# Sparse spike-coded top-2 mixture-of-experts feed-forward with residual add

A Trainium2 kernel in raw Bass, and a series of changes to it. Each change is traced through the code, then its result is given.

The kernel turns 2048 tokens into spikes, compacts the active tokens into 256 slots, routes each slot to two of eight experts, and adds the expert output to `x`. The PE counts and places (slot, expert) pairs and their spike events. DVE builds one-hot maps and row indices from those counts, Pool gathers the needed `w1` rows, and ACT applies the Gelu between `hidden(d)` and `project(d)`, with two experts sharing each d of D = 4. PSUM banks are reused from stage to stage, for instance bank 4 for `place_ps` and then for `HID[1][0]`. Counting semaphores order the engines, and on DVE the `vec` count, raised by `link` and `loose`, orders dependent steps. A count of satisfied conditions in `verdict` decides whether a general path recomputes everything.

## The inputs

The reference program's inputs, by name, type and shape:

~~~text
x: float32 [32, 64, 256]
cond_1024: float32 [32, 256]
L0_ffn_router_w: float32 [8, 256]
L0_ffn_w1: float32 [8, 256, 1024]
L0_ffn_w2: float32 [8, 1024, 256]
~~~

## The kernel

This version passes the check below. Parts that the changes do not touch are left out, as marked.

~~~python
from contextlib import ExitStack
import concourse.bass as bass
import numpy as np
from concourse import mybir
F32 = mybir.dt.float32
F32R = mybir.dt.float32r
BF16 = mybir.dt.bfloat16
I32 = mybir.dt.int32
U32 = mybir.dt.uint32
ALU = mybir.AluOpType
ACT = mybir.ActivationFunctionType
AX_X = mybir.AxisListType.X
P = 128
DT = np.float32(0.001)
SPIKE = float(np.float32(1.0) / DT)
TOP_K = 2
CAP_FACTOR = 1.25
HALF_ULP = 2.0 ** -25
RUN_MAX = 0.49
FAR = 4096.0
def adaln_ffn_kernel(nc, x, cond, router_w, w1, w2, out):
    B, T, H = x.shape
    E, _, FFN = w1.shape
    N = B * T
    TILES = N // P
    BPT = P // T
    KC = H // P
    FC = FFN // P
    CH = FC // 2
    CAP = max(1, int(CAP_FACTOR * N / E * TOP_K))
    ST = 2
    SLOTS = ST * P
    PAIRS = P
    HALF = PAIRS // 2
    EVENTS = P
    JM = 8
    D = E // 2
    JE = 3
    LANES = EVENTS + JE - 1
    MI = 3
    X_MAX = RUN_MAX / (T * float(DT)) - 0.05
    PARTS = ((0, 10), (10, TILES))
    WARM_START = 8
    WARM = (3, 3, 3, 3)
    POOL_TILES = 1
    XG = TILES // 2
    GW = 2 * H
# ... lines 48 to 52 left out
    with ExitStack() as ctx:
        def sb(name, shape, dt=F32):
            return ctx.enter_context(nc.sbuf_tensor(name, shape, dt))
        def psum(name, shape, dt=F32):
            return ctx.enter_context(nc.psum_tensor(name, shape, dt))
        def sem(name):
            return ctx.enter_context(nc.semaphore(name))
# ... lines 60 to 89 left out
        RING = 4
# ... lines 91 to 93 left out
        XW = H + 4
# ... lines 95 to 125 left out
        gate1 = sb("gate1", [P, ST])
        gate2 = sb("gate2", [P, ST])
        gates_a = sb("gates_a", [P, ST, E])
        gates_b = sb("gates_b", [P, ST, E])
        gates = sb("gates", [P, ST, E])
        gates_r = sb("gates_r", [P, ST, E])
        PI = 4
        pair_info = sb("pair_info", [P, ST, PI, E], BF16)
        has = sb("has", [P, ST, JE])
        off_has = sb("off_has", [P, ST, E, JE])
        ev_info = sb("ev_info", [P, ST, E, JE, MI], BF16)
        ev_lane = sb("ev_lane", [P, ST, E, LANES], BF16)
        spare_theta = spare_sb[:, :, :].rearrange("p j c -> p (j c)")
        ev_pair = sb("ev_pair", [P, D, PAIRS])
        map_got = sb("map_got", [P, D, MI])
        pair_map = sb("pair_map", [P, ST, E, HALF], BF16)
        w1_index = sb("w1_index", [P, D], I32)
        w1_got = sb("w1_got", [P, D, FFN])
        w2_sb = sb("w2_sb", [P, E, FC, H])
        hT = spare_theta[:, 0:2 * FC * PAIRS].rearrange(
            "p (d f n) -> p d f n", d=2, f=FC)
        y = rate[:, 0, :, :]
        pairs = sb("pairs", [PAIRS, D, PI])
        pair_a = sb("pair_a", [PAIRS, D])
        pair_gate = sb("pair_gate", [PAIRS, D])
        to_out = sb("to_out", [PAIRS, D, SLOTS])
        ffn_out = floors[:, 0:2, :, :].rearrange("p a b c -> p (a b c)").bitcast(F32).rearrange(
            "p (t c) -> p t c", t=ST)
        out_index = sb("out_index", [P, ST], I32)
        far_index = sb("far_index", [P, 1], I32)
        x_rows = sb("x_rows", [P, ST, H])
        NV = 1 + 1 + ST + 1 + 2 * ST * E
        faults = sb("faults", [P, NV])
        fine = sb("fine", [P, NV])
        fine_sum = sb("fine_sum", [P, 1])
        fine_all = sb("fine_all", [1, 1])
        verdict = sb("verdict", [1, 1], I32)
        warm = sb("warm", [P, 3])
        carry_f = sb("carry_f", [P, 1])
        gs_i = sb("gs_i", [P, KC, B], I32)
# ... lines 166 to 183 left out
        GQ = 4
        NQ = TILES // GQ
        V = 28
# ... lines 187 to 236 left out
        exps = sem("exps")
        chose = sem("chose")
        ranked = sem("ranked")
        routes = sem("routes")
        placed = sem("placed")
        maps_set = sem("maps_set")
        info_set2 = sem("info_set2")
        mapped = sem("mapped")
        map_out = sem("map_out")
        combined = sem("combined")
        out_set = sem("out_set")
        rows_clear = sem("rows_clear")
        index_set = sem("index_set")
        rows_in = sem("rows_in")
        y_ready = sem("y_ready")
        pairs_mapped = sem("pairs_mapped")
        few_in = sem("few_in")
        indexed = sem("indexed")
        pair_mm = sem("pair_mm")
        paired = sem("paired")
        w1_in = [sem(f"w1_in{i}") for i in range(D)]
        h_ready = sem("h_ready")
        h_done = sem("h_done")
        y_set = sem("y_set")
        added = sem("added")
        summed_up = sem("summed_up")
        verdict_mm = sem("verdict_mm")
        verdict_set = sem("verdict_set")
        warm_set = sem("warm_set")
        warmed = sem("warmed")
        turned = sem("turned")
        turned_out = sem("turned_out")
        gx_in = sem("gx_in")
        g_vec = sem("g_vec")
        g_rates = sem("g_rates")
        g_cums = sem("g_cums")
        g_xts = sem("g_xts")
        g_logits = sem("g_logits")
        g_max = sem("g_max")
        g_exps = sem("g_exps")
# ... lines 277 to 280 left out
        h_mm = sem("h_mm")
        h_act = sem("h_act")
        y_mm = sem("y_mm")
        y_add = sem("y_add")
        out_done = sem("out_done")
        CUM = [bank[i] for i in (0, 1, 2, 6)]
        DIF = [bank[3 + i] for i in range(3)]
        within_ps = bank[7][:, 32:32 + TILES]
        total_ps_s = bank[7][:, 64:64 + TILES]
        slotsT_ps = [bank[k][:, 0:SLOTS] for k in range(KC)]
        info_ps = bank[6][:, 32:32 + ST * 3].rearrange("p (t i) -> p t i", t=ST)
        keyed_ps = [bank[2 + t][:, 0:H] for t in range(ST)]
        logit_s = bank[4][:, 0:ST * E].rearrange("p (t e) -> p t e", t=ST)
        rank_ps_s = bank[5][:, 0:ST * 2 * E].rearrange("p (t e) -> p t e", t=ST)
        place_ps = bank[4][:, 64:64 + ST * 2 * E].rearrange("p (t e) -> p t e", t=ST)
        pair_ps = bank[0][:, 32:32 + PI * D].rearrange("p (d i) -> p d i", d=D)
        verdict_ps = bank[6][0:1, 0:1]
        MAP = [bank[i][:, 0:MI] for i in (0, 1, 6, 7)]
        OUT = [bank[t][:, 0:H] for t in range(ST)]
        HID = [[bank[2], bank[3]], [bank[4], bank[5]]]
        Y = [bank[6][:, 0:H], bank[7][:, 0:H]]
        csum = bank[0][:, 0:KC * P].rearrange("p (k n) -> p k n", k=KC)
        logit = bank[1][:, 0:E]
        rank_ps = bank[2][:, 0:TOP_K * E]
        total_ps = bank[3][:, 0:TOP_K * E]
        block = ctx.enter_context(nc.Block())
        @block.sync
        def _(sp):
            sp.dma_start(cond3[0:B, :], cond).then_inc(small_in, 16)
            for g in range(XG):
                sp.dma_start(x_sb[:, 2 * g:2 * g + 2, :], x_tiles[:, 2 * g:2 * g + 2, :]).then_inc(x_in[g], 16)
            for e in range(E):
                if e == E // 2:
                    for d in range(D):
                        sp.wait_ge(w1_in[d], 16)
                sp.dma_start(w2_sb[:, e, :, :], w2[e].rearrange("(f p) c -> p f c", p=P)).then_inc(w2_in[e], 16)
                if e == E // 2 - 1:
                    for g in range(XG):
                        sp.wait_ge(x_in[g], 16)
                    sp.dma_start(out_tiles, x_sb[:, :, :]).then_inc(copied, 16)
            sp.wait_ge(copied, 16)
            sp.wait_ge(verdict_set, 1)
            with sp.If(sp.value_load(verdict[0:1, 0:1]) != P * NV):
                sp.wait_ge(added, 16 * ST)
                with sp.Fori(0, TILES) as j:
                    sp.wait_ge(g_rates, j + 1)
                    sp.dma_start(g_x[:, :], x_tiles[:, bass.ds(j, 1), :].rearrange("p a c -> p (a c)")).then_inc(gx_in, 16)
                with sp.Fori(0, E // 2) as pair:
                    for side in range(2):
                        e = pair * 2 + side
                        sp.wait_ge(y_mm, pair * (2 * NQ) + 1)
                        sp.dma_start(g_w1[:, side, :, :], w1[bass.ds(e, 1), :, :].rearrange("e (k p) f -> p (e k) f", p=P)).then_inc(w_in[side], 16)
                        sp.dma_start(g_w2[:, side, :, :], w2[bass.ds(e, 1), :, :].rearrange("e (k p) c -> p (e k) c", p=P)).then_inc(w_in[side], 16)
                sp.wait_ge(y_add, E * NQ * GQ + 1)
                sp.dma_start(out_tiles, g_acc[:, :, :]).then_inc(out_done, 16)
                sp.wait_ge(out_done, 16)
            sp.wait_ge(added, 16 * ST)
        @block.gpsimd
        def _(pool):
# ... lines 340 to 365 left out
            def numbers(out, pattern, base=0, step=0):
                return g.iota(out, pattern, base=base, channel_multiplier=step,
                              allow_small_or_imprecise_dtypes=True)
            g.memset(odd_from[:, :], 0.0).then_inc(consts, 1)
            numbers(slot1[:, :], [[1, SLOTS]], 1).then_inc(slot1_set, 1)
            numbers(spikes[:, :, H], [[0, TILES]], step=1).then_inc(masks, 1)
            numbers(spikes[:, :, H + 1], [[1, TILES]]).then_inc(masks, 1)
            g.memset(carry[:, :], 1.0).then_inc(masks, 1)
            g.memset(x_bound[:, :], -X_MAX).then_inc(masks, 1)
            g.memset(before[:, 0:1], 0.0).then_inc(masks, 1)
            numbers(lane_no[:, :], [[1, LANES]], 1 - JE).then_inc(masks, 1)
            numbers(eight[:, :], [[1, JM]]).then_inc(masks, 1)
            numbers(part[:, :], [[0, 1]], step=1).then_inc(masks, 1)
            numbers(far_index[:, :], [[0, 1]], N).then_inc(far_set, 1)
            numbers(slot_no[:, :], [[P, ST]], step=1).then_inc(masks, 1)
            numbers(desc[:, :], [[-1, E]], E).then_inc(masks, 1)
            g.memset(first_two[:, :], 0.0).then_inc(consts, 1)
# ... lines 383 to 385 left out
            pool.wait_ge(consts, 11)
            g.memset(odd_from[:, 1:E:2], HALF / P).then_inc(masks, 1)
            g.memset(first_two[:, 0:1], 1.0).then_inc(masks, 1)
            g.memset(first_two[:, E + 1:E + 2], 1.0).then_inc(masks, 1)
# ... lines 390 to 403 left out
            for j in range(TILES - POOL_TILES, TILES):
                g.tensor_scalar(to_slot[:, j, :], slot1[:, :], slot_of[:, j:j + 1], None, ALU.is_equal).then_inc(slotted2, 1)
            def gather(d):
                if d < 2:
                    pool.wait_ge(cleared, 2)
                else:
                    pool.wait_ge(far_clear, 2)
                pool.wait_ge(indexed, d + 1)
                g.indirect_dma_start(
                    out=w1_got[:, d, :], out_offset=None, in_=w1_rows[:, :],
                    in_offset=bass.IndirectOffsetOnAxis(ap=w1_index[:, d:d + 1], axis=0),
                    bounds_check=E * H - 1, oob_is_err=False, compute_op=ALU.bypass).then_inc(w1_in[d], 16)
# ... lines 416 to 420 left out
            for t in range(ST):
                g.indirect_dma_start(
                    out=x_rows[:, t, :], out_offset=None, in_=x_in_rows[:, :],
                    in_offset=bass.IndirectOffsetOnAxis(ap=out_index[:, t:t + 1], axis=0),
                    bounds_check=N - 1, oob_is_err=False, compute_op=ALU.bypass).then_inc(rows_in, 16)
            pool.wait_ge(copied, 16)
            for t in range(ST):
                pool.wait_ge(out_set, t + 1)
# ... lines 429 to 433 left out
        MASKS = 24
        @block.tensor
        def _(pe):
            def keep_warm(n):
                for _ in range(n):
                    nc.tensor.matmul(bank[2][:, 0:4 * P], ones_b[:, :],
                                     ones_b[:, :].unsqueeze(1).to_broadcast([P, 4, P]), start=True, stop=True)
# ... lines 441 to 457 left out
            def difference(g):
                pe.wait_ge(floored, g + 1)
                if g == 2:
                    pe.wait_ge(router_out, 1)
                if g >= 3:
                    pe.wait_ge(counted, 2 * (g - 2))
                nc.tensor.matmul(DIF[g % 3][:, 0:GW], step_seq[:, :],
                                 floors[:, g % RING, :, :].rearrange("p j c -> p (j c)"),
                                 start=True, stop=True).then_inc(diffs, 1)
            def count_active(part):
                lo, hi = PARTS[part]
                pe.wait_ge(act_set, part + 1)
                pe.wait_ge(masks, MASKS)
                nc.tensor.matmul(within_ps[:, lo:hi], cum_tile[:, :], active[:, lo:hi], start=True, stop=True)
                nc.tensor.matmul(total_ps_s[:, lo:hi], ones_b[:, :], active[:, lo:hi], start=True, stop=True).then_inc(prefixed, 1)
            pe.wait_ge(ones_set, 1)
            keep_warm(WARM_START)
# ... lines 475 to 486 left out
            def compact_tile(j):
                if j < TILES - POOL_TILES:
                    pe.wait_ge(slotted, j + 1)
                else:
                    pe.wait_ge(slotted2, j + 1 - (TILES - POOL_TILES))
                for k in range(KC):
                    mm = nc.tensor.matmul(slotsT_ps[k], spikes[:, j, k * P:(k + 1) * P], to_slot[:, j, :],
                                          start=(j == 0), stop=(j == TILES - 1))
                return mm
# ... lines 496 to 503 left out
            def take_info(t):
                for j in range(TILES):
                    mm = nc.tensor.matmul(info_ps[:, t, :], to_slot[:, j, t * P:(t + 1) * P], spikes[:, j, H:H + 3],
                                          start=(j == 0), stop=(j == TILES - 1))
                mm.then_inc(informed, 1)
# ... lines 509 to 522 left out
            def count_slots(dst, src):
                for t in range(ST):
                    mm = nc.tensor.matmul(dst[:, t, :], cum_tile[:, :], src[:, t, :], start=True, stop=(t == 0))
                    for before_t in range(t):
                        mm = nc.tensor.matmul(dst[:, t, :], ones_b[:, :], src[:, before_t, :],
                                              start=False, stop=(before_t == t - 1))
                return mm
# ... lines 530 to 538 left out
                    nc.tensor.matmul(place_ps[:, t, E + 1::2], ones_b[:, :], routed[:, u, E::2],
                                     start=False, stop=False, skip_group_check=True)
                mm = nc.tensor.matmul(place_ps[:, t, :], cum_tile[:, :], routed[:, t, :], start=False, stop=True)
            mm.then_inc(placed, 1)
            def make_map(d):
                n = 0
                for e in (2 * d, 2 * d + 1):
                    pe.wait_ge(maps_set, e + 1)
                    for t in range(ST):
                        for i in range(JE):
                            at = JE - 1 - i
                            mm = nc.tensor.matmul(MAP[d], ev_lane[:, t, e, at:at + EVENTS], ev_info[:, t, e, i, :],
                                                  start=(n == 0), stop=(n == 2 * ST * JE - 1))
                            n += 1
                mm.then_inc(mapped, 1)
            def take_pairs():
                pe.wait_ge(info_set2, 1)
                pe.wait_ge(pairs_mapped, E)
                for d in range(D):
                    for side in range(2):
                        at = slice(side * HALF, (side + 1) * HALF)
                        for t in range(ST):
                            mm = nc.tensor.matmul(pair_ps[at, d, :], pair_map[:, t, 2 * d + side, :], pair_info[:, t, :, 2 * d + side],
                                                  start=(t == 0), stop=(t == ST - 1))
                mm.then_inc(pair_mm, 1)
            def hidden(d):
                pe.wait_ge(w1_in[d], 16)
                pe.wait_ge(map_out, d + 1)
                for half in range(2):
                    if d >= 2:
                        pe.wait_ge(h_done, 2 * (d - 2) + half + 1)
                    for i in range(CH):
                        f = half * CH + i
                        mm = nc.tensor.matmul(HID[d % 2][half][:, i * PAIRS:(i + 1) * PAIRS],
                                              w1_got[:, d, f * P:(f + 1) * P], ev_pair[:, d, :], start=True, stop=True)
                    mm.then_inc(h_ready, 1)
            def project(d):
                pe.wait_ge(map_out, D)
                if d >= 2:
                    pe.wait_ge(y_set, d - 1)
                for f in range(FC):
                    if f % CH == 0:
                        pe.wait_ge(h_done, 2 * d + f // CH + 1)
                    for side in range(2):
                        if f == 0:
                            pe.wait_ge(w2_in[2 * d + side], 16)
                        at = slice(side * HALF, (side + 1) * HALF)
                        mm = nc.tensor.matmul(Y[d % 2][at, :], hT[:, d % 2, f, at], w2_sb[:, 2 * d + side, f, :],
                                              start=(f == 0), stop=(f == FC - 1))
                mm.then_inc(y_ready, 1)
            def combine(d):
                pe.wait_ge(paired, d + 1)
                pe.wait_ge(y_set, d + 1)
                for t in range(ST):
                    nc.tensor.matmul(OUT[t], to_out[:, d, t * P:(t + 1) * P], y[:, d % 2, :],
                                     start=(d == 0), stop=(d == D - 1)).then_inc(combined, 1)
            for d in range(D):
                make_map(d)
                keep_warm(WARM[d])
            hidden(0)
            hidden(1)
            project(0)
            take_pairs()
            hidden(2)
            project(1)
            combine(0)
            hidden(3)
            project(2)
            combine(1)
            project(3)
            combine(2)
            combine(3)
            pe.wait_ge(summed_up, 1)
            nc.tensor.matmul(verdict_ps, fine_sum[:, :], carry_f[:, :], start=True, stop=True).then_inc(verdict_mm, 1)
            pe.wait_ge(verdict_set, 1)
            with pe.If(pe.value_load(verdict[0:1, 0:1]) != P * NV):
                pe.wait_ge(added, 16 * ST)
# ... lines 616 to 620 left out
                with pe.Fori(0, TILES) as j:
# ... lines 622 to 630 left out
                    nc.tensor.matmul(rank_ps, cum_tile[:, :], g_oh[:, :], start=True, stop=True)
                    nc.tensor.matmul(total_ps, ones_b[:, :], g_oh[:, :], start=True, stop=True).then_inc(g_ranks, 1)
                pe.wait_ge(g_routed, 1)
                with pe.Fori(0, E // 2) as pair:
                    for side in range(2):
                        with pe.Fori(0, NQ) as q:
                            step = (pair * 2 + side) * NQ + q
                            pe.wait_ge(w_in[side], pair * 32 + 32)
                            for f in range(FC):
                                if f < 2:
# ... lines 641 to 656 left out
        def _(act):
# ... lines 658 to 660 left out
            def clear_got(d):
                nc.scalar.copy(w1_got[:, d, :], zero1[:, 0:1].to_broadcast([P, FFN])).then_inc(cleared, 1)
            act.wait_ge(warm_set, 2)
            clear_got(0)
# ... lines 665 to 667 left out
            for g in range(2):
                act.wait_ge(x_in[g], 16)
                nc.scalar.activation(rate[:, g, :, :].rearrange("p j c -> p (j c)"),
                                     x_sb[:, 2 * g:2 * g + 2, :].rearrange("p j c -> p (j c)"),
                                     ACT.Relu, scale=float(DT)).then_inc(first_rates, 1)
            def take_spikes(g):
                act.wait_ge(diffs, g + 1)
                for i in range(2):
                    j = 2 * g + i
                    nc.scalar.activation(spikes[:, j, 0:H], DIF[g % 3][:, i * H:(i + 1) * H], ACT.Copy,
                                         accum_out=count[:, j:j + 1]).then_inc(counted, 1)
# ... lines 679 to 682 left out
            def gelu(d):
                if d >= 2:
                    act.wait_ge(y_ready, d - 1)
                for half in range(2):
                    act.wait_ge(h_ready, 2 * d + half + 1)
                    nc.scalar.activation(hT[:, d % 2, half * CH:(half + 1) * CH, :].rearrange("p f n -> p (f n)"),
                                         HID[d % 2][half][:, 0:CH * PAIRS], ACT.Gelu, scale=SPIKE).then_inc(h_done, 1)
            act.wait_ge(compactT, 1)
            nc.scalar.copy(spikesT[:, 0, :], slotsT_ps[0]).then_inc(spikesT_out, 1)
# ... lines 692 to 719 left out
        def _(dve):
            v = nc.vector
            steps = [0]
            def link(ins):
                steps[0] += 1
                ins.then_inc(vec, 1)
                dve.wait_ge(vec, steps[0])
            def loose(ins):
                steps[0] += 1
                ins.then_inc(vec, 1)
# ... lines 730 to 743 left out
            def take_rates(g):
                dve.wait_ge(x_in[g], 16)
                v.tensor_scalar(rate[:, g % RING, :, :], x_sb[:, 2 * g:2 * g + 2, :], 0.0, float(DT),
                                ALU.max, ALU.mult).then_inc(rates, 1)
            def mark_active(part):
                lo, hi = PARTS[part]
                dve.wait_ge(counted, hi)
                v.tensor_scalar(active[:, lo:hi], count[:, lo:hi], 0.5, None, ALU.is_gt).then_inc(act_set, 1)
                v.tensor_copy(spikes[:, lo:hi, H + 2], count[:, lo:hi]).then_inc(info_set, 1)
            def take_slots(part, maps=()):
# ... lines 754 to 759 left out
                for j in maps[0:1]:
                    map_slots(j)
                dve.wait_ge(vec, steps[0])
                loose(v.tensor_tensor(rank_t[:, lo:hi], within_ps[:, lo:hi], before[:, lo:hi], ALU.add))
                for j in maps[1:2]:
                    map_slots(j)
                dve.wait_ge(vec, steps[0])
                v.tensor_tensor(slot_of[:, lo:hi], rank_t[:, lo:hi], active[:, lo:hi], ALU.mult).then_inc(slots_set, 1)
                for j in maps[2:3]:
                    map_slots(j)
                dve.wait_ge(slots_set, part + 1)
            def map_slots(j):
                v.tensor_scalar(to_slot[:, j, :], slot1[:, :], slot_of[:, j:j + 1], None, ALU.is_equal).then_inc(slotted, 1)
            dve.wait_ge(router_t, 1)
            v.tensor_copy(routerT[:, :, :], bank[5][:, 0:KC * E].rearrange("p (k e) -> p k e", k=KC)).then_inc(router_out, 1)
            for g in range(XG):
                dve.wait_ge(cums, g + 1)
                if g >= RING:
                    dve.wait_ge(diffs, g - RING + 1)
                v.tensor_scalar(floors[:, g % RING, :, :].rearrange("p j c -> p (j c)"), CUM[g % 4][:, 0:GW],
                                0.0, None, ALU.is_ge).then_inc(floored, 1)
                if g + 2 < XG:
                    take_rates(g + 2)
                dve.wait_ge(vec, steps[0])
                if g == 0:
                    dve.wait_ge(router_out, 1)
# ... lines 786 to 803 left out
            for j in range(10, TILES - POOL_TILES):
                map_slots(j)
            v.tensor_scalar(unused[:, :], slot_no[:, :], before[:, TILES:TILES + 1], FAR, ALU.is_ge, ALU.mult).then_inc(inactive_set, 1)
            dve.wait_ge(compactT, 1)
            v.tensor_copy(spikesT[:, 1, :], slotsT_ps[1]).then_inc(spikesT_out2, 1)
# ... lines 809 to 814 left out
            link(v.scalar_tensor_tensor(token_no[:, :], slot_info[:, :, 1], float(P), slot_info[:, :, 0], ALU.mult, ALU.add))
            v.tensor_tensor(inactive[:, :], token_no[:, :], slot_no[:, :], ALU.subtract).then_inc(inactive_set, 1)
            dve.wait_ge(exps, 1)
            for t in range(ST):
                loose(v.max(best[:, t, :], expo[:, t, :]))
            dve.wait_ge(vec, steps[0])
            for t in range(ST):
                loose(v.max_index(best_at[:, t, :], best[:, t, :], expo[:, t, :]))
            dve.wait_ge(vec, steps[0])
            for k in range(TOP_K):
                v.tensor_tensor(chosen[:, :, k * E:(k + 1) * E], eight[:, :].unsqueeze(1).to_broadcast([P, ST, E]),
                                best_at[:, :, k].unsqueeze(2).to_broadcast([P, ST, E]), ALU.is_equal).then_inc(chose, 1)
            dve.wait_ge(keyed_mm, 1)
            for t in range(ST):
# ... lines 829 to 835 left out
            v.tensor_tensor(routed[:, :, E:2 * E], routed[:, :, 0:E],
                            slot_info[:, :, 2].unsqueeze(2).to_broadcast([P, ST, E]), ALU.mult).then_inc(routes, 1)
            dve.wait_ge(vec, steps[0])
            link(v.tensor_scalar(has[:, :, :], chan[:, :, 0:JE], 0.0, None, ALU.is_gt))
            per_expert = lambda a: a.unsqueeze(2).to_broadcast([P, ST, E, JE])
# ... lines 841 to 844 left out
            loose(v.tensor_tensor(ev_info[:, :, :, :, 0], per_expert(chan[:, :, 0:JE]), per_event(routed[:, :, 0:E]), ALU.mult))
            dve.wait_ge(vec, steps[0] - 1)
            loose(v.tensor_tensor(ev_info[:, :, :, :, 1], off_has[:, :, :, :], per_event(routed[:, :, 0:E]), ALU.mult))
            dve.wait_ge(placed, 1)
            loose(v.tensor_tensor(pair_at[:, :, :], place_ps[:, :, 0:E], routed[:, :, 0:E], ALU.mult))
            loose(v.tensor_tensor(ev_start[:, :, :], place_ps[:, :, E:2 * E], routed[:, :, E:2 * E], ALU.subtract))
            dve.wait_ge(vec, steps[0] - 1)
            loose(v.tensor_tensor(ev_info[:, :, :, :, 2], per_expert(has[:, :, :]), per_event(pair_at[:, :, :]), ALU.mult))
            dve.wait_ge(vec, steps[0])
            def make_lanes(e):
                for t in range(ST):
                    ins = v.tensor_scalar(ev_lane[:, t, e, :], lane_no[:, :], ev_start[:, t, e:e + 1], None, ALU.is_equal)
                ins.then_inc(maps_set, 1)
            def make_index(d):
                dve.wait_ge(mapped, d + 1)
                link(v.tensor_copy(map_got[:, d, :], MAP[d]))
                v.scalar_tensor_tensor(w1_index[:, d:d + 1], map_got[:, d, 0:1], 2 * d * H - 1 + FAR, map_got[:, d, 1:2],
                                       ALU.add, ALU.add).then_inc(indexed, 1)
            def pair_events(d):
                v.tensor_scalar(ev_pair[:, d, :], slot1[:, 0:PAIRS], map_got[:, d, 2:3], None, ALU.is_equal).then_inc(map_out, 1)
            def take_y(d):
                dve.wait_ge(y_ready, d + 1)
                if d >= 2:
                    dve.wait_ge(combined, ST * (d - 1))
                v.tensor_scalar(y[:, d % 2, :], Y[d % 2], pair_gate[:, d:d + 1], None, ALU.mult).then_inc(y_set, 1)
            make_lanes(0)
            make_lanes(1)
            make_lanes(2)
            make_index(0)
            make_lanes(3)
            loose(v.tensor_copy(places[:, :, :], place_ps))
            pair_events(0)
            make_lanes(4)
            make_index(1)
            make_lanes(5)
            pair_events(1)
            make_lanes(6)
            make_index(2)
            make_lanes(7)
            pair_events(2)
            v.tensor_tensor(out_index[:, :], token_no[:, :], unused[:, :], ALU.add).then_inc(index_set, 1)
            make_index(3)
            link(v.tensor_tensor(top_sum[:, :], best[:, :, 0], best[:, :, 1], ALU.add))
            pair_events(3)
            link(v.reciprocal(top_inv[:, :], top_sum[:, :]))
            loose(v.tensor_tensor(gate1[:, :], best[:, :, 0], top_inv[:, :], ALU.mult))
            link(v.tensor_tensor(gate2[:, :], best[:, :, 1], top_inv[:, :], ALU.mult))
            for k, (dst, gate) in enumerate(((gates_a, gate1), (gates_b, gate2))):
                loose(v.tensor_tensor(dst[:, :, :], kept[:, :, k * E:(k + 1) * E],
                                      gate[:, :].unsqueeze(2).to_broadcast([P, ST, E]), ALU.mult))
            dve.wait_ge(vec, steps[0])
            link(v.tensor_tensor(gates[:, :, :], gates_a[:, :, :], gates_b[:, :, :], ALU.add))
            link(v.tensor_copy(pair_info[:, :, 0, :], gates[:, :, :]))
            link(v.tensor_tensor(gates_r[:, :, :], gates[:, :, :], pair_info[:, :, 0, :], ALU.subtract))
            link(v.tensor_copy(pair_info[:, :, 1, :], gates_r[:, :, :]))
            loose(v.tensor_scalar(pair_info[:, :, 3, :], slot_no[:, :].unsqueeze(2).to_broadcast([P, ST, E]), 1.0, None, ALU.add))
            v.tensor_tensor(pair_info[:, :, 2, :], gates_r[:, :, :], pair_info[:, :, 1, :], ALU.subtract).then_inc(info_set2, 1)
            for e in range(E):
                for t in range(ST):
                    ins = v.tensor_scalar(pair_map[:, t, e, :], slot1[:, e % 2 * HALF:(e % 2 + 1) * HALF], pair_at[:, t, e:e + 1],
                                          None, ALU.is_equal)
                ins.then_inc(pairs_mapped, 1)
            dve.wait_ge(pair_mm, 1)
            link(v.tensor_copy(pairs[:, :, :], pair_ps))
            link(v.tensor_tensor(pair_a[:, :], pairs[:, :, 0], pairs[:, :, 1], ALU.add))
            link(v.tensor_tensor(pair_gate[:, :], pair_a[:, :], pairs[:, :, 2], ALU.add))
            take_y(0)
            for d in range(D):
                v.tensor_scalar(to_out[:, d, :], slot1[:, :], pairs[:, d, 3:4], None, ALU.is_equal).then_inc(paired, 1)
            C = 1
            link(v.tensor_scalar(in_range[:, :], cond3[:, :], 0.0, None, ALU.is_ge))
            link(v.scalar_tensor_tensor(theta_r[:, :], cond3[:, :], 1.0, in_range[:, :], ALU.is_lt, ALU.mult))
            link(v.tensor_reduce(theta[:, 0:1], theta_r[:, :], AX_X, ALU.add))
            loose(v.tensor_scalar(faults[0:3 * B, C:C + 1], theta[:, 0:1], -1.0, float(H), ALU.mult, ALU.add))
            C += 1
            loose(v.tensor_scalar(faults[:, C:C + 1], before[:, TILES:TILES + 1], -float(SLOTS), None, ALU.add))
            C += 1
            link(v.tensor_reduce(hits[:, :], has[:, :, :], AX_X, ALU.add))
            loose(v.tensor_tensor(faults[:, C:C + ST], hits[:, :], slot_info[:, :, 2], ALU.not_equal))
            C += ST
            for first, room in ((0, HALF), (1, PAIRS)):
                loose(v.tensor_scalar(faults[:, C:C + ST * D].rearrange("p (t e) -> p t e", t=ST),
                                      places[:, :, first:E:2], -float(room), None, ALU.add))
                C += ST * D
# ... lines 929 to 932 left out
            dve.wait_ge(x_seen, 1)
            dve.wait_ge(vec, steps[0])
            take_y(1)
            link(v.tensor_scalar(fine[:, :], faults[:, :], 0.0, None, ALU.is_le))
            v.tensor_reduce(fine_sum[:, :], fine[:, :], AX_X, ALU.add).then_inc(summed_up, 1)
            take_y(2)
            take_y(3)
            dve.wait_ge(rows_in, 16 * ST)
            for t in range(ST):
                dve.wait_ge(combined, ST * (D - 1) + t + 1)
                v.tensor_tensor(ffn_out[:, t, :], OUT[t], x_rows[:, t, :], ALU.add).then_inc(out_set, 1)
            dve.wait_ge(verdict_mm, 1)
            link(v.tensor_copy(fine_all[:, :], verdict_ps))
            v.tensor_copy(verdict[:, :], fine_all[:, :]).then_inc(verdict_set, 1)
            dve.wait_ge(verdict_set, 1)
            with dve.If(dve.value_load(verdict[0:1, 0:1]) != P * NV):
# ... lines 949 to 952 left out
                setup = [0]
                def set_up(ins):
                    setup[0] += 1
                    ins.then_inc(turned_out, 1)
                    dve.wait_ge(turned_out, setup[0])
                set_up(v.tensor_copy(stateT[:, :, :], bank[0][:, 0:KC * B].rearrange("p (k b) -> p k b", k=KC)))
# ... lines 959 to 963 left out
                with dve.Fori(0, TILES) as j:
                    done = [0]
                    def link(ins):
                        done[0] += 1
                        ins.then_inc(g_vec, 1)
                        dve.wait_ge(g_vec, j * V + done[0])
                    one = lambda n: g_one[:, n:n + 1]
# ... lines 971 to 984 left out
                    for k in range(KC):
                        link(v.tensor_tensor(spk[:, k * BPT:(k + 1) * BPT, 0], fl[:, k * BPT:(k + 1) * BPT, 0],
                                                     floor_stateT[:, k, bass.ds(j * BPT, BPT)], ALU.subtract))
                    v.tensor_scalar(g_xt[:, :, :], g_sp[:, :, :], SPIKE, None, ALU.mult).then_inc(g_xts, 1)
                    dve.wait_ge(g_xts, j + 1)
                    link(v.tensor_copy(g_XT[:, :, bass.ds(j * P, P)], g_xt[:, :, :]))
                    dve.wait_ge(g_logits, j + 1)
                    link(v.tensor_reduce(one(0), logit, AX_X, ALU.max))
                    v.tensor_scalar(one(1), one(0), -1.0, None, ALU.mult).then_inc(g_max, 1)
                    dve.wait_ge(g_exps, j + 1)
                    link(v.tensor_reduce(one(2), g_e[:, :], AX_X, ALU.max))
# ... lines 996 to 1001 left out
                    link(v.tensor_reduce(one(5), g_key[:, :], AX_X, ALU.max))
                    v.tensor_scalar(g_oh[:, E:2 * E], desc[:, :], one(5), None, ALU.is_equal).then_inc(g_hot, 1)
                    link(v.tensor_tensor(one(6), one(2), one(4), ALU.add))
                    link(v.reciprocal(one(7), one(6)))
# ... lines 1006 to 1017 left out
                with dve.Fori(0, E) as e:
                    with dve.Fori(0, NQ) as q:
# ... lines 1020 to 1024 left out
                        for s in range(GQ):
                            a = g_acc[:, bass.ds(q * GQ + s, 1), :].rearrange("p a c -> p (a c)")
                            v.scalar_tensor_tensor(a, bank[2 + s][:, 0:H], g_gcol[:, s:s + 1], a, ALU.mult, ALU.add).then_inc(y_add, 1)
_INS = ["x", "cond_1024", "L0_ffn_router_w", "L0_ffn_w1", "L0_ffn_w2"]
_OUTS = [((32, 64, 256), "float32")]
def kernel(**inputs):
# ... lines 1031 to 1036 left out
    for name in _INS:
        a = _np.ascontiguousarray(inputs[name])
        arrays[f"in_{name}_dram"] = a
        args.append(nc.dram_tensor(f"in_{name}_dram", a.shape, _mybir.dt.from_np(a.dtype), kind="ExternalInput").ap())
    for i, (shape, dtype) in enumerate(_OUTS):
        dt = _mybir.dt.from_np(_np.dtype(dtype))
        args.append(nc.dram_tensor(f"out_{i}_dram", shape, dt, kind="ExternalOutput").ap())
# ... lines 1044 to 1047 left out
~~~

## The check

Each version is built for the chip and then run in the instruction-level simulator with its race detector on. The run must end, and the outputs must be finite and agree with the reference within bounds. A version can fail by a data race (a PSUM bank conflict among them), a semaphore race, a deadlock, NaN or inf, wrong values, a read of memory that it has not written, or a refusal by the build. The simulator fills memory that was never written with NaN and refuses most reads of bytes that still belong to an earlier tile.

## Change 1, to the kernel above

~~~diff
--- before.py
+++ after.py
@@ -258,6 +258,8 @@
         h_ready = sem("h_ready")
         h_done = sem("h_done")
         y_set = sem("y_set")
+        y_hi_set = sem("y_hi_set")
+        y_lo_set = sem("y_lo_set")
         added = sem("added")
         summed_up = sem("summed_up")
         verdict_mm = sem("verdict_mm")
@@ -310,14 +312,13 @@
             for g in range(XG):
                 sp.dma_start(x_sb[:, 2 * g:2 * g + 2, :], x_tiles[:, 2 * g:2 * g + 2, :]).then_inc(x_in[g], 16)
             for e in range(E):
-                if e == E // 2:
+                if e == E - 2:
                     for d in range(D):
                         sp.wait_ge(w1_in[d], 16)
                 sp.dma_start(w2_sb[:, e, :, :], w2[e].rearrange("(f p) c -> p f c", p=P)).then_inc(w2_in[e], 16)
-                if e == E // 2 - 1:
-                    for g in range(XG):
-                        sp.wait_ge(x_in[g], 16)
-                    sp.dma_start(out_tiles, x_sb[:, :, :]).then_inc(copied, 16)
+            for g in range(XG):
+                sp.wait_ge(x_in[g], 16)
+            sp.dma_start(out_tiles, x_sb[:, :, :]).then_inc(copied, 16)
             sp.wait_ge(copied, 16)
             sp.wait_ge(verdict_set, 1)
             with sp.If(sp.value_load(verdict[0:1, 0:1]) != P * NV):
~~~

The change declares two semaphores, `y_hi_set` and `y_lo_set`, moves the sync queue's `w1_in` waits from `e == E // 2` to `e == E - 2`, and issues the `out_tiles` copy after all `w2_sb` loads. Two things are to be checked: whether every gather that raises `w1_in` can finish without `copied`, and whether `x_sb` still holds the input when the later copy reads it.

`gather(d)` waits for `cleared` or `far_clear` and for `indexed`, never for `copied`. `indexed` comes from `make_index(d)`, which waits for `mapped`, and `make_map(d)` waits for `maps_set` from `make_lanes`. All four `make_map` calls stand before `hidden(0)` on the PE, so this chain needs no `w2_in` either. Pool's `pool.wait_ge(copied, 16)` follows the `x_rows` gathers and stands directly before the waits for `out_set`, which itself needs `combine(3)` and so all four `w1_in`; the `w1` gathers are therefore issued before it. With E = 8, of the `w2_sb` loads the sync queue holds back only those for e = 6 and 7, which `project(3)` awaits after `hidden(3)`. The four waits are met, and the last loads and the copy follow.

`x_sb` is filled by XG = 8 loads, each raising its own `x_in[g]` by 16. Ahead of the general path the printed engine lines only read it, and `hT`, `y` and `ffn_out` are views of `spare_sb`, `rate` and `floors`. The sync queue waits for all eight semaphores before the copy, so the copy reads the whole input. `y_hi_set` and `y_lo_set` are neither raised nor awaited.

Verdict: it passes the check.

Result: the version passed the check.

## Change 2, to the kernel above

~~~diff
--- before.py
+++ after.py
@@ -138,16 +138,16 @@
         spare_theta = spare_sb[:, :, :].rearrange("p j c -> p (j c)")
         ev_pair = sb("ev_pair", [P, D, PAIRS])
         map_got = sb("map_got", [P, D, MI])
-        pair_map = sb("pair_map", [P, ST, E, HALF], BF16)
+        attr = sb("attr", [P, D, PI])
+        attr_sum = sb("attr_sum", [P, D])
+        ev_attr = sb("ev_attr", [P, D, 2])
         w1_index = sb("w1_index", [P, D], I32)
         w1_got = sb("w1_got", [P, D, FFN])
         w2_sb = sb("w2_sb", [P, E, FC, H])
         hT = spare_theta[:, 0:2 * FC * PAIRS].rearrange(
             "p (d f n) -> p d f n", d=2, f=FC)
         y = rate[:, 0, :, :]
-        pairs = sb("pairs", [PAIRS, D, PI])
-        pair_a = sb("pair_a", [PAIRS, D])
-        pair_gate = sb("pair_gate", [PAIRS, D])
+        pairs = sb("pairs", [PAIRS, D, 2])
         to_out = sb("to_out", [PAIRS, D, SLOTS])
         ffn_out = floors[:, 0:2, :, :].rearrange("p a b c -> p (a b c)").bitcast(F32).rearrange(
             "p (t c) -> p t c", t=ST)
@@ -249,7 +249,8 @@
         index_set = sem("index_set")
         rows_in = sem("rows_in")
         y_ready = sem("y_ready")
-        pairs_mapped = sem("pairs_mapped")
+        attr_mm = sem("attr_mm")
+        attr_set = sem("attr_set")
         few_in = sem("few_in")
         indexed = sem("indexed")
         pair_mm = sem("pair_mm")
@@ -293,7 +294,8 @@
         logit_s = bank[4][:, 0:ST * E].rearrange("p (t e) -> p t e", t=ST)
         rank_ps_s = bank[5][:, 0:ST * 2 * E].rearrange("p (t e) -> p t e", t=ST)
         place_ps = bank[4][:, 64:64 + ST * 2 * E].rearrange("p (t e) -> p t e", t=ST)
-        pair_ps = bank[0][:, 32:32 + PI * D].rearrange("p (d i) -> p d i", d=D)
+        pair_ps = bank[0][:, 32:32 + 2 * D].rearrange("p (d i) -> p d i", d=D)
+        attr_ps = bank[1][:, 32:32 + PI * D].rearrange("p (d i) -> p d i", d=D)
         verdict_ps = bank[6][0:1, 0:1]
         MAP = [bank[i][:, 0:MI] for i in (0, 1, 6, 7)]
         OUT = [bank[t][:, 0:H] for t in range(ST)]
@@ -551,15 +553,20 @@
                                                   start=(n == 0), stop=(n == 2 * ST * JE - 1))
                             n += 1
                 mm.then_inc(mapped, 1)
+            def take_attrs():
+                pe.wait_ge(info_set2, 1)
+                for d in range(D):
+                    n = 0
+                    for e in (2 * d, 2 * d + 1):
+                        for t in range(ST):
+                            mm = nc.tensor.matmul(attr_ps[:, d, :], ev_lane[:, t, e, JE - 1:JE - 1 + EVENTS], pair_info[:, t, :, e],
+                                                  start=(n == 0), stop=(n == 2 * ST - 1))
+                            n += 1
+                mm.then_inc(attr_mm, 1)
             def take_pairs():
-                pe.wait_ge(info_set2, 1)
-                pe.wait_ge(pairs_mapped, E)
+                pe.wait_ge(attr_set, 1)
                 for d in range(D):
-                    for side in range(2):
-                        at = slice(side * HALF, (side + 1) * HALF)
-                        for t in range(ST):
-                            mm = nc.tensor.matmul(pair_ps[at, d, :], pair_map[:, t, 2 * d + side, :], pair_info[:, t, :, 2 * d + side],
-                                                  start=(t == 0), stop=(t == ST - 1))
+                    mm = nc.tensor.matmul(pair_ps[:, d, :], ev_pair[:, d, :], ev_attr[:, d, :], start=True, stop=True)
                 mm.then_inc(pair_mm, 1)
             def hidden(d):
                 pe.wait_ge(w1_in[d], 16)
@@ -597,6 +604,7 @@
                 keep_warm(WARM[d])
             hidden(0)
             hidden(1)
+            take_attrs()
             project(0)
             take_pairs()
             hidden(2)
@@ -866,7 +874,7 @@
                 dve.wait_ge(y_ready, d + 1)
                 if d >= 2:
                     dve.wait_ge(combined, ST * (d - 1))
-                v.tensor_scalar(y[:, d % 2, :], Y[d % 2], pair_gate[:, d:d + 1], None, ALU.mult).then_inc(y_set, 1)
+                v.tensor_scalar(y[:, d % 2, :], Y[d % 2], pairs[:, d, 0:1], None, ALU.mult).then_inc(y_set, 1)
             make_lanes(0)
             make_lanes(1)
             make_lanes(2)
@@ -897,20 +905,20 @@
             link(v.tensor_copy(pair_info[:, :, 0, :], gates[:, :, :]))
             link(v.tensor_tensor(gates_r[:, :, :], gates[:, :, :], pair_info[:, :, 0, :], ALU.subtract))
             link(v.tensor_copy(pair_info[:, :, 1, :], gates_r[:, :, :]))
-            loose(v.tensor_scalar(pair_info[:, :, 3, :], slot_no[:, :].unsqueeze(2).to_broadcast([P, ST, E]), 1.0, None, ALU.add))
+            loose(v.scalar_tensor_tensor(pair_info[:, :, 3, :], slot_no[:, :].unsqueeze(2).to_broadcast([P, ST, E]), 1.0,
+                                         routed[:, :, 0:E], ALU.add, ALU.mult))
+            dve.wait_ge(vec, steps[0])
             v.tensor_tensor(pair_info[:, :, 2, :], gates_r[:, :, :], pair_info[:, :, 1, :], ALU.subtract).then_inc(info_set2, 1)
-            for e in range(E):
-                for t in range(ST):
-                    ins = v.tensor_scalar(pair_map[:, t, e, :], slot1[:, e % 2 * HALF:(e % 2 + 1) * HALF], pair_at[:, t, e:e + 1],
-                                          None, ALU.is_equal)
-                ins.then_inc(pairs_mapped, 1)
+            dve.wait_ge(attr_mm, 1)
+            link(v.tensor_copy(attr[:, :, :], attr_ps))
+            loose(v.tensor_copy(ev_attr[:, :, 1], attr[:, :, 3]))
+            link(v.tensor_tensor(attr_sum[:, :], attr[:, :, 0], attr[:, :, 1], ALU.add))
+            v.tensor_tensor(ev_attr[:, :, 0], attr_sum[:, :], attr[:, :, 2], ALU.add).then_inc(attr_set, 1)
             dve.wait_ge(pair_mm, 1)
             link(v.tensor_copy(pairs[:, :, :], pair_ps))
-            link(v.tensor_tensor(pair_a[:, :], pairs[:, :, 0], pairs[:, :, 1], ALU.add))
-            link(v.tensor_tensor(pair_gate[:, :], pair_a[:, :], pairs[:, :, 2], ALU.add))
             take_y(0)
             for d in range(D):
-                v.tensor_scalar(to_out[:, d, :], slot1[:, :], pairs[:, d, 3:4], None, ALU.is_equal).then_inc(paired, 1)
+                v.tensor_scalar(to_out[:, d, :], slot1[:, :], pairs[:, d, 1:2], None, ALU.is_equal).then_inc(paired, 1)
             C = 1
             link(v.tensor_scalar(in_range[:, :], cond3[:, :], 0.0, None, ALU.is_ge))
             link(v.scalar_tensor_tensor(theta_r[:, :], cond3[:, :], 1.0, in_range[:, :], ALU.is_lt, ALU.mult))
~~~

The change replaces `pair_map` with two matmul steps, `take_attrs` and `take_pairs`, carrying gates and slot numbers through `ev_lane` and `ev_pair`. Two things are to be checked: whether each pair receives its own gate and slot exactly once through `ev_attr`, and whether `attr_ps` in `bank[1]` is written and read only when `MAP[1]` is consumed and `OUT[1]` not yet begun.

`lane_no` starts at 1 - JE = -2, so the slice `JE - 1:JE - 1 + EVENTS` of `ev_lane` is 1 at event m only where m equals `ev_start`, a pair's first event. An unrouted slot's `ev_start` can equal another pair's start; column 3 is therefore multiplied by `routed`, and the gate columns are products with `kept`. `ev_pair` sends up to JE = 3 events to a pair, but only the first carries values, so each gate and slot arrives once. Slot numbers up to 256 are exact in BF16. The `link` on `attr_sum` also covers `ev_attr` column 1, and `project(0)` has waited for `map_out` of 4 before `take_pairs` reads `ev_pair`.

`make_index(1)` copies `MAP[1]` with a `link`, before DVE raises `info_set2`, for which `take_attrs` waits. After `placed`, that wait needs nothing more from the PE than `mapped`, and all `make_map` calls precede it. DVE reads `attr_ps` after `attr_mm` and then raises `attr_set`; `take_pairs` waits for it, and `combine(0)` first writes `OUT[1]` behind that. Bank 1 has one user at a time.

Verdict: it passes the check.

Result: the version passed the check.

## Change 3, on top of change 2

~~~diff
--- before.py
+++ after.py
@@ -880,7 +880,7 @@
             make_lanes(2)
             make_index(0)
             make_lanes(3)
-            loose(v.tensor_copy(places[:, :, :], place_ps))
+            dve.wait_ge(vec, steps[0])
             pair_events(0)
             make_lanes(4)
             make_index(1)
~~~

The change replaces the copy of `place_ps` into `places` before `pair_events(0)` with a wait on `vec` for `steps[0]`. Two things are to be checked: whether the `vec` count named by the new wait is reached by instructions already issued, and whether `places` is written before the `faults` computation reads it.

`steps[0]` at the new wait counts the `link` and `loose` instructions issued so far. The last of them is the `link` in `make_index(0)`, which already waited for this same count. `make_lanes(3)` raises `maps_set` and adds nothing to `vec`. The wait therefore names a value already reached and passes at once.

`places` had one printed write, `loose(v.tensor_copy(places[:, :, :], place_ps))`, and this is the line that the diff takes away. A wait moves no data. The read remains: the loop `for first, room in ((0, HALF), (1, PAIRS))` takes `places[:, :, first:E:2]`, four columns for each of ST = 2 slot tiles per pass, and writes the difference from 64 or 128 into `faults`. No printed line has filled those columns by then.

The first pass of that loop thus reads SBUF bytes that nothing wrote. On a chip it would matter too: `fine` is `faults` compared with 0, and its sum becomes `verdict`, so leftover bytes would decide whether the general path runs. The version reads `places` uninitialised.

Verdict: it reads memory that it has not written, or goes out of bounds.

Result: the version read memory that it had not written, or went out of bounds.

~~~text
RuntimeError: Attempt to read data for sbuf tensor places (id: 66) accessed memory that's uninitialized
~~~

## Change 4, on top of change 2

~~~diff
--- before.py
+++ after.py
@@ -604,7 +604,6 @@
                 keep_warm(WARM[d])
             hidden(0)
             hidden(1)
-            take_attrs()
             project(0)
             take_pairs()
             hidden(2)
@@ -880,7 +879,6 @@
             make_lanes(2)
             make_index(0)
             make_lanes(3)
-            loose(v.tensor_copy(places[:, :, :], place_ps))
             pair_events(0)
             make_lanes(4)
             make_index(1)
@@ -890,6 +888,7 @@
             make_index(2)
             make_lanes(7)
             pair_events(2)
+            loose(v.tensor_copy(places[:, :, :], place_ps))
             v.tensor_tensor(out_index[:, :], token_no[:, :], unused[:, :], ALU.add).then_inc(index_set, 1)
             make_index(3)
             link(v.tensor_tensor(top_sum[:, :], best[:, :, 0], best[:, :, 1], ALU.add))
~~~

The change removes the call of `take_attrs()` from the tensor queue and moves the copy of `place_ps` into `places` from before `pair_events(0)` to after `pair_events(2)`. Two things are to be checked: whether the moved copy reads `place_ps` before `hidden(1)` writes `bank[4]`, and whether some issued instruction raises `attr_mm` for the vector queue's wait.

The copy reads `place_ps` in `bank[4]`, and `hidden(1)` writes `HID[1][0]`, also `bank[4]`. `hidden(1)` waits for `w1_in[1]`, which rests on `make_index(1)`, and for `map_out` of 2, which `pair_events(1)` completes. Through `make_map(3)` and `maps_set` of 8 the PE has also waited for `make_lanes(7)`. After that DVE issues `pair_events(2)` and only then the moved copy. No semaphore that the PE has waited for covers the copy, so the matmul and the DVE read may meet in one bank on the same quadrants, which the PSUM page of the Trainium skill describes as a collision that the hardware does not arbitrate.

`attr_mm` is raised only inside `take_attrs`, which nothing calls any more. DVE stops at `dve.wait_ge(attr_mm, 1)` and never raises `attr_set`, and the PE then stops in `take_pairs`. That is a second fault, a deadlock.

The race is met first: `hidden(1)` precedes `project(0)` and `take_pairs` on the PE, the copy precedes the `attr_mm` wait on DVE, and neither needs `attr_mm`. The version fails by the unordered accesses to bank 4.

Verdict: it fails with a data race.

Result: the version failed with a data race.

~~~text
PsumBankConflict: PSUM bank conflict (core 0): PE WRITE(bank4) and the earlier DVE READ(bank4) both use PSUM bank 4, partitions 0-31, and nothing orders them: the earlier instruction is DVE instruction #106 and engine PE is only synchronized with DVE instructions through #104. Two engines may not access one 2048-byte PSUM bank within the same 32-partition quadrant at the same time, reads included and whether or not their bytes overlap (here partitions 0-127 on DVE and 0-127 on PE): the bank is one single-ported RAM per partition and the hardware does not arbitrate. On trn2 the NEFF runs to completion and NRT reports TRAINIUM_NC_ERROR_TYPE_PSUM_COLLISION (NRT_EXEC_COMPLETED_WITH_ERR, code 1004), a colliding read can return corrupted data and a colliding Activation or DVE write is mostly dropped; measured for every pairing of a PE write, an Activation read or write and a DVE read or write in one block, clean across quadrants and across banks. Order the two with a semaphore wait, or put them on different banks. (neuron-cc's scheduler fences such pairs, in a pass concourse does not run; Tile serializes the accesses to each PSUM bank.)
[cut]
~~~
